# A change to a kernel

A Trainium2 kernel in raw Bass. Each change is traced through the code before it is run; then its result is given, and at the end why.

## The inputs

The reference program's inputs, by name, type and shape:

~~~text
x: float32 [4, 512, 128]
ctx_1024: float32 [4, 77, 128]
mask_1x1xSxS2_ik1: int32 [1, 1, 512, 77]
mask_BxS2_bf1: bool [4, 77]
L0_attn_W_charge: float32 [1, 128]
L0_attn_b_charge: float32 [1]
L0_attn_W_shell: float32 [64, 128]
L0_attn_b_shell: float32 [64]
L0_attn_omega: float32 [32, 64]
L0_attn_rff_bias: float32 [32]
L0_attn_W_combine: float32 [64, 320]
L0_attn_W_v: float32 [128, 128]
L0_attn_b_v: float32 [128]
L0_attn_W_out: float32 [128, 128]
L0_attn_b_out: float32 [128]
L0_attn_log_temp: float32 []
L0_xattn_w_q: float32 [128, 128]
L0_xattn_w_k: float32 [128, 128]
L0_xattn_w_v: float32 [128, 128]
L0_xattn_w_o: float32 [128, 128]
L0_ffn_W_r: float32 [128, 128]
L0_ffn_W_k: float32 [128, 128]
L0_ffn_W_v: float32 [128, 128]
L0_ffn_mu_r: float32 [128]
L0_ffn_mu_k: float32 [128]
L1_attn_w_qkv: float32 [384, 128]
L1_attn_w_proj: float32 [128, 128]
L1_attn_b_proj: float32 [128]
L1_xattn_W: float32 [128, 256]
L1_xattn_b: float32 [128]
L1_ffn_ln_g: float32 [128]
L1_ffn_ln_b: float32 [128]
L1_ffn_router_w: float32 [128, 8]
L1_ffn_up_W: float32 [8, 128, 512]
L1_ffn_up_b: float32 [8, 512]
L1_ffn_down_W: float32 [8, 512, 128]
L1_ffn_down_b: float32 [8, 128]
L1_ffn_spec0_W: float32 [2, 512, 512]
L1_ffn_spec0_b: float32 [2, 512]
L1_ffn_ln0_g: float32 [2, 512]
L1_ffn_ln0_b: float32 [2, 512]
L1_ffn_spec1a_W: float32 [2, 512, 256]
L1_ffn_spec1a_b: float32 [2, 256]
L1_ffn_spec1b_W: float32 [2, 256, 512]
L1_ffn_spec1b_b: float32 [2, 512]
L1_ffn_ln1_g: float32 [2, 512]
L1_ffn_ln1_b: float32 [2, 512]
L1_ffn_spec2_W: float32 [2, 512, 512]
L1_ffn_spec2_b: float32 [2, 512]
L2_attn_Wq: float32 [128, 128]
L2_attn_bq: float32 [128]
L2_attn_Wk: float32 [128, 128]
L2_attn_bk: float32 [128]
L2_attn_Wv: float32 [128, 128]
L2_attn_bv: float32 [128]
L2_attn_Wo: float32 [128, 128]
L2_attn_bo: float32 [128]
L2_xattn_g_x: float32 [128]
L2_xattn_b_x: float32 [128]
L2_xattn_g_l: float32 [128]
L2_xattn_b_l: float32 [128]
L2_xattn_w_q: float32 [128, 512]
L2_xattn_w_kv: float32 [128, 1024]
L2_xattn_w_out: float32 [512, 128]
L2_xattn_g_o: float32 [128]
L2_xattn_b_o: float32 [128]
L2_ffn_clip_x: float32 [1]
L2_ffn_clip_down: float32 [1]
L2_ffn_w_gate: float32 [352, 128]
L2_ffn_w_up: float32 [352, 128]
L2_ffn_w_down: float32 [128, 352]
L3_attn_w_qkv: float32 [384, 128]
L3_attn_w_proj: float32 [128, 128]
L3_xattn_Wq: float32 [128, 128]
L3_xattn_bq: float32 [128]
L3_xattn_Wk: float32 [128, 128]
L3_xattn_bk: float32 [128]
L3_xattn_Wv: float32 [128, 128]
L3_xattn_bv: float32 [128]
L3_xattn_Wo: float32 [128, 128]
L3_xattn_bo: float32 [128]
L3_ffn_router_w: float32 [8, 128]
L3_ffn_experts_bias: float32 [8]
L3_ffn_w1: float32 [8, 128, 256]
L3_ffn_w3: float32 [8, 128, 256]
L3_ffn_w2: float32 [8, 256, 128]
L3_ffn_sw1: float32 [1, 128, 256]
L3_ffn_sw3: float32 [1, 128, 256]
L3_ffn_sw2: float32 [1, 256, 128]
~~~

## The kernel

This version passes the check below. Parts that the changes do not touch are left out, as marked.

~~~python
from contextlib import ExitStack
import concourse.bass as bass
import numpy as np
from concourse import mybir
ALU = mybir.AluOpType
ACT = mybir.ActivationFunctionType
AX = mybir.AxisListType.X
F32 = mybir.dt.float32
BF16 = mybir.dt.bfloat16
I32 = mybir.dt.int32
U8 = mybir.dt.uint8
U32 = mybir.dt.uint32
P = 128
B, S, SC = 4, 512, 77
CP = 96
NT = S // P
# ... lines 17 to 20 left out
BT = B
NEG = -float(2 ** 100)
# ... lines 23 to 25 left out
class Count:
    def __init__(self, eng, sem):
        self.eng, self.sem, self.n = eng, sem, 0
# ... lines 29 to 31 left out
    def wait(self):
        self.eng.wait_ge(self.sem, self.n)
class Core:
    def __init__(self, nc, ctx):
        self.nc, self.ctx, self.used = nc, ctx, None
        self.PS = ctx.enter_context(nc.psum_tensor("PS", [P, 8, 512], F32))
        self.X = self.sb("X", [P, BT * NT, P])
# ... lines 39 to 46 left out
        self.causal_b = self.sb("causal_b", [P, P], BF16)[:, :]
        self.causalT_b = self.sb("causalT_b", [P, P], BF16)[:, :]
    def sb(self, name, shape, dt=F32):
        return self.ctx.enter_context(self.nc.sbuf_tensor(name, shape, dt))
    def xt(self, b):
        return self.XT[:, b, 1:S + 1]
    def stage(self, name, signals, body, also=()):
        nc = self.nc
        with ExitStack() as own:
            held = ExitStack()
            sems = [held.enter_context(nc.semaphore(f"{name}_{s}")) for s in signals + ["statted", "rooted", "xt_copied"]]
            *_, self.statted, self.rooted, self.copied = sems
            self.clear()
            outer, self.ctx = self.ctx, own
# ... lines 61 to 63 left out
            self.ctx = outer
# ... lines 65 to 81 left out
    def norm_half_stats(self, y, step, b, h):
        v = self.nc.vector
        if y is not None:
            step(v.tensor_tensor(self.R[:, b, h], y, self.X[:, b * NT + h.start:b * NT + h.stop, :], ALU.add))
# ... lines 86 to 95 left out
    def norm_half_apply(self, dve, normed, b, n, i):
# ... lines 97 to 100 left out
        for t in range(h.start, h.stop):
            v.tensor_scalar(self.X[:, b * NT + t, :], self.R[:, b, t, :], self.MV[:, b, t, 0:1], self.rstd[:, b, t:t + 1],
# ... lines 103 to 115 left out
    def norm_tensor(self, pe, normed, turned, b, n):
        for i, h in enumerate(HALVES):
            if n:
                pe.wait_ge(self.copied, 2 * n + i - 1)
            for t in range(h.start, h.stop):
                pe.wait_ge(normed, n * NT + t + 1)
                ins = self.nc.tensor.transpose(self.PS[:, 2 + i, t * P:(t + 1) * P], self.X[:, b * NT + t, :], self.ident)
# ... lines 123 to 128 left out
class Dispatch:
    TILES = B * S * 2 // P + 7
    def __init__(self, k, name, d, rows, placed):
# ... lines 132 to 142 left out
        self.expert_i = k.sb(name + "_expert_i", [P, T], I32)
# ... lines 144 to 146 left out
        self.place_i = k.sb(name + "_place_i", [P, 2 * N], I32)
        self.row_i = k.sb(name + "_row_i", [P, 2 * N], I32)
        self.tile_i = k.sb(name + "_tile_i", [P, 2 * N], I32)
# ... lines 150 to 157 left out
        self.to = k.sb(name + "_to", [P, T], U32)
# ... lines 159 to 163 left out
    def constants_vector(self, step):
        v = self.k.nc.vector
        step.eng.wait_ge(self.d["landed"], 16)
# ... lines 167 to 223 left out
    def spread_vector(self, step, tiled, spread):
# ... lines 225 to 228 left out
        step.eng.wait_ge(tiled, 1)
# ... lines 230 to 247 left out
    def list_vector(self, step, bank, known):
        v, T = self.k.nc.vector, self.TILES
        ids = bank[:, 0:T]
        step(v.tensor_scalar(self.shift[:, :], ids, float(B * S) + 0.5, -float(B * S), ALU.is_gt, ALU.mult))
# ... lines 252 to 263 left out
CAUSAL = (
    ('L', 0, 0, 0), ('L', 0, 0, 1), ('V', -1, 2, 1), ('A', 1, 0, 0), ('X', -1, 3), ('L', 0, 0, 2), ('A', 1, 1, 0), ('L', 0, 0, 3),
    ('A', 1, 2, 0), ('B', 0, 0, 0), ('F', -2), ('B', 0, 0, 1), ('A', 1, 2, 1), ('B', 0, 0, 2), ('A', 1, 3, 0), ('B', 0, 0, 3),
    ('B', 0, 1, 0), ('A', 1, 3, 1), ('X', 0, 0), ('P', 1), ('B', 0, 1, 1), ('B', 0, 1, 2), ('Q', 2, 1), ('V', -1, 3, 1), ('B', 0, 1, 3),
    ('B', 0, 2, 0), ('Q', 2, 0), ('B', 0, 2, 1), ('B', 0, 2, 2), ('K', 2, 0), ('V', 0, 0, 1), ('B', 0, 2, 3), ('X', 0, 1), ('B', 0, 3, 0),
    ('T', 1), ('X', 0, 2), ('K', 2, 1), ('B', 0, 3, 1), ('B', 0, 3, 2), ('V', 0, 1, 1), ('A', 2, 0, 1), ('B', 0, 3, 3), ('A', 2, 1, 1),
# ... lines 270 to 275 left out
FULL = (
    ('B', 0, 0, 0), ('B', 0, 0, 1), ('V', -1, 2, 2), ('B', 0, 0, 2), ('A', 1, 0, 0), ('B', 0, 0, 3), ('Q', 2, 0), ('B', 0, 1, 0),
    ('A', 1, 1, 1), ('B', 0, 1, 1), ('Q', 2, 1), ('A', 1, 2, 1), ('B', 0, 1, 2), ('B', 0, 1, 3), ('K', 2, 0), ('A', 1, 3, 0),
    ('B', 0, 2, 0), ('B', 0, 2, 1), ('A', 1, 3, 1), ('K', 2, 1), ('B', 0, 2, 2), ('P', 1), ('V', 0, 0, 2), ('A', 2, 0, 1), ('B', 0, 2, 3),
    ('B', 0, 3, 0), ('F', -2), ('T', 1), ('B', 0, 3, 1), ('B', 0, 3, 2), ('A', 2, 1, 0), ('B', 0, 3, 3), ('A', 2, 2, 0),
# ... lines 281 to 286 left out
def attention16(k, name, w, cross=None, mask=None, causal=False):
# ... lines 288 to 305 left out
    def projections(b):
        return [("J", b, i) for i in range(4 if causal else 3)] if b < BT else []
# ... lines 308 to 341 left out
    for m in range(NG if crossed else 0):
# ... lines 343 to 345 left out
        base += [("B", m, 0, 0)] + nxt[:1] + [("B", m, 0, 1)]
        base += [("T", m + 1)] if m + 1 < NG else []
        base += [("V", m - 1, 0, 1)] if m else []
        base += [("B", m, 0, 2)] + nxt[1:] + [("B", m, 0, 3)]
# ... lines 350 to 352 left out
    else:
        group, batch = (CAUSAL, CAUSAL_BATCH) if causal else (FULL, FULL_BATCH)
# ... lines 355 to 380 left out
    last_b = lambda m: ub["B", m, len(KT) - 1, HG - 1]
# ... lines 382 to 386 left out
    clips = {u[1:]: i + 1 for i, u in enumerate([u for u in order if u[0] == "X"])}
    home = lambda m, kt: HG * ((m * ROUND + kt) % sets)
    def body(block, projected, high_made, rest_made, middle_made, low_made, zeroed, v_taken, stack_ready, taken_a,
# ... lines 390 to 398 left out
        Mp = k.sb(name + "Mp", [P, 2, NT, P], BF16)
# ... lines 400 to 403 left out
        if causal:
# ... lines 405 to 413 left out
        def _(pe):
            pe.wait_ge(w["landed"], 16)
            mm = nc.tensor.matmul
            def emptied(u):
# ... lines 418 to 427 left out
                if kind == "K" and not causal:
# ... lines 429 to 439 left out
            for u in order:
# ... lines 441 to 485 left out
                elif kind == "A":
# ... lines 487 to 489 left out
                    if u == first_a[m]:
                        mine = [x for x in gathers(m) + (gathers(m - 1) if crossed and m % 2 else [])]
                        pe.wait_ge(taken_a, max(uq[x] for x in mine) + 1)
                        if not causal:
                            pe.wait_ge(taken_v, max(uk[x] for x in mine if x in uk) + 1)
                    pp = 2 * g + hp
                    if crossed:
                        for par in range(2):
                            for t in range(NT):
                                ins = mm(PS[:, bank + par, t * nk:(t + 1) * nk], QS[:, pp, t * P:(t + 1) * P], keys(m)[:, pp, par, :],
                                         start=True, stop=not mask, skip_group_check=True)
                            if mask:
                                ins = mm(PS[:, bank + par, 0:NT * nk], k.ident_b, mask[0].rearrange("p t n -> p (t n)"), start=False,
                                         stop=True, skip_group_check=True)
                    else:
                        kc = (qt + 1) * P if causal else nk
                        for par in range(2):
                            o = PS[:, bank + par, 0:kc]
                            ins = mm(o, QS[:, pp, qt * P:(qt + 1) * P], keys(m)[:, pp, par, 0:kc], start=True, stop=not causal)
                            if causal:
                                ins = mm(o[:, qt * P:kc], k.ident_b, k.causal_b, start=False, stop=True)
                    ins.then_inc(pair_ready, 1)
                elif kind == "T":
                    pe.wait_ge(max_split, m + 1)
                    for hp in range(2):
                        for qt in range(NT):
                            ins = mm(PS[:, bank + hp, qt * P:(qt + 1) * P], Mp[:, hp, qt, :], k.ident_b, start=True, stop=True)
                    ins.then_inc(pair_ready, 1)
                elif kind in "BL":
# ... lines 519 to 530 left out
                    q0 = kt * P if causal else 0
                    if kind == "L":
                        ins = mm(o, k.maxrows[:, par, :], QS[:, pp, :], start=True, stop=True)
                    else:
                        k0, kn = KT[kt]
                        o = o[0:kn, q0:S]
                        ins = mm(o, keys(m)[:, pp, par, k0:k0 + kn], QS[:, pp, q0:S], start=True, stop=not (mask or causal))
                        if mask:
                            ins = mm(o, k.ident_b[0:kn, 0:kn], mask[1], start=False, stop=True)
                        if causal:
                            ins = mm(o[:, 0:P], k.ident_b, k.causalT_b, start=False, stop=True)
                    ins.then_inc(s_ready, 1)
                elif kind == "V":
                    b = m // G
                    va = Va[:, b % 2]
                    for kt in range(u[2], u[2] + u[3]):
                        if m == 0 and kt == 0:
                            pe.wait_ge(zeroed, 4)
                        if kt == 0 and g == 0:
                            pe.wait_ge(v_taken, b + 1)
                            if causal:
                                pe.wait_ge(v_summed, b + 1)
                        if causal:
                            pe.wait_ge(clipped, clips[m, kt])
                        else:
                            pe.wait_ge(exp_done, ub["B", m, kt, HG - 1] + 1)
                        if kt == 0 and m >= 1:
                            pe.wait_ge(o_copied, m)
                        q0 = kt * P if causal else 0
                        if causal and kt == 1:
# ... lines 561 to 590 left out
                elif kind == "N":
                    b = u[1]
                    for t in range(NT):
                        pe.wait_ge(normed, b * NT + t + 1)
                        ins = nc.tensor.transpose(PS[:, own, t * P:(t + 1) * P], k.X[:, b * NT + t, :], k.ident)
                    ins.then_inc(turned, 1)
        @block.gpsimd
        def _(pool):
# ... lines 599 to 603 left out
            g.memset(Mp[:, :, :, :], 0.0).then_inc(zeroed, 1)
# ... lines 605 to 612 left out
        def _(act):
            for u in order:
# ... lines 615 to 627 left out
                elif kind in "QK":
# ... lines 629 to 643 left out
                    else:
                        if m >= G:
                            act.wait_ge(s_ready, last_b(m - G) + 1)
                        if causal:
# ... lines 648 to 651 left out
                elif kind in "BL":
# ... lines 653 to 662 left out
                    else:
# ... lines 664 to 666 left out
                        kn, q0 = KT[kt][1], kt * P if causal else 0
# ... lines 668 to 684 left out
        def _(dve):
# ... lines 686 to 690 left out
            for u in order:
                kind, m = u[0], u[1]
                g = m % G
                if kind == "J":
# ... lines 695 to 707 left out
                    if i == 2:
# ... lines 709 to 715 left out
                        if causal:
# ... lines 717 to 725 left out
                elif kind == "K" and not causal:
# ... lines 727 to 738 left out
                elif kind == "A":
# ... lines 740 to 746 left out
                    else:
                        kc = (qt + 1) * P if causal else nk
                        v.tensor_reduce(M[:, m % 2, qt, 2 * hp:2 * hp + 2], PS[:, bank:bank + 2, 0:kc], AX, ALU.max,
                                        negate=True).then_inc(pair_free, 1)
                elif kind == "P":
# ... lines 752 to 755 left out
                    if causal:
# ... lines 757 to 759 left out
                    high, middle, low = (Mp[:, :, :, 32 + i:P:64] for i in range(3))
# ... lines 761 to 772 left out
                elif kind == "X":
                    kt = u[2]
                    dve.wait_ge(exp_done, ub["B", m, kt, HG - 1] + 1)
                    e = E[:, home(m, kt):home(m, kt) + HG, kt * P:S]
                    v.scalar_tensor_tensor(e, e, 1.0, LB[:, m % 2, :, kt * P:S], ALU.min, ALU.max).then_inc(clipped, 1)
                elif kind == "F":
# ... lines 779 to 784 left out
                    if causal:
# ... lines 786 to 808 left out
CROSS = (
    (("O", -1, 0), ("F", -2), ("X", 0, 0, 0), ("O", -1, 1), ("X", 0, 0, 1), ("S", 1, 0), ("X", 0, 1, 0), ("X", 0, 1, 1), ("S", 1, 1)),
    {0: ((6, ("Q", 1)),), 1: ((0, ("Y", -1, 0)), (5, ("C", -1, 1)), (8, ("W", -1, 1)),), 2: ((4, ("Y", -1, 1)), (5, ("N", -1, 0)), (7, ("N", -1, 1)),), 3: ((4, ("C", 0, 0)), (7, ("W", 0, 0)),)},
)
def cross_attention(k, name, w, mask=None):
# ... lines 814 to 830 left out
    before = dict(zip(singles[1:], singles))
    def body(block, kb_ready, kb_made, ks_first, ks_rest, q_ready, q_taken, v_ready, v_taken, s_ready, maxed, shifted, exped, e_turned,
# ... lines 833 to 844 left out
        def _(pe):
            mm = nc.tensor.matmul
            pe.wait_ge(w["landed"], 16)
# ... lines 848 to 859 left out
            for u in order:
# ... lines 861 to 863 left out
                if kind == "K":
                    mm(PS[:, 5, 0:BT * SC], w["wk"], k.CT[:, :, :].rearrange("p b n -> p (b n)"), start=True, stop=True).then_inc(kb_ready, 1)
                elif kind == "V":
                    for b in range(BT):
                        o = PS[0:SC, 4, b * P:(b + 1) * P]
                        ins = mm(o, k.CT[:, b, :], w["wv"], start=True, stop=bias["bv"] is None)
# ... lines 870 to 874 left out
                elif kind == "S":
# ... lines 876 to 885 left out
                    for g in range(2):
                        if mask is not None:
                            mm(PS[:, 2 * (n % 2) + g, 0:CW], k.ident_b, mask[:, qt:qt + 1, :].broadcast_to([P, HG, SC]), start=True, stop=False,
                               skip_group_check=True)
                    for half in range(2):
                        for g in range(2):
                            c0, rows = qt * P + 64 * half, slice(64 * g, 64 * g + 64)
                            ins = mm(PS[64 * half:64 * half + 64, 2 * (n % 2) + g, 0:CW], Q[rows, b % 2, c0:c0 + 64],
                                     KS[rows, b, HG * p:HG * p + HG, :].rearrange("p j n -> p (j n)"), start=mask is None, stop=True,
                                     skip_group_check=True)
                    ins.then_inc(s_ready, 1)
                elif kind == "X":
# ... lines 898 to 945 left out
                elif kind == "N":
                    h = u[2]
                    for t in range(2):
                        pe.wait_ge(normed, b * NT + 2 * h + t + 1)
                        ins = nc.tensor.transpose(PS[:, 7, t * P:(t + 1) * P], k.X[:, b * NT + 2 * h + t, :], k.ident)
                    ins.then_inc(turned, 1)
        @block.gpsimd
        def _(pool):
# ... lines 954 to 957 left out
            pool.wait_ge(w["landed"], 16)
# ... lines 959 to 965 left out
        def _(act):
            act.wait_ge(w["landed"], 16)
            for u in order:
# ... lines 969 to 985 left out
                elif kind == "X":
# ... lines 987 to 1008 left out
        def _(dve):
            v = nc.vector
            step = Count(dve, steps)
            dve.wait_ge(w["landed"], 16)
# ... lines 1013 to 1036 left out
                elif kind == "W":
                    h = u[2]
                    dve.wait_ge(out_ready, 2 * b + h + 1)
                    k.norm_half_stats(PS[:, 7, 0:2 * P].rearrange("p (t d) -> p t d", d=P), step, b, HALVES[h])
                elif kind == "Y":
                    k.norm_half_apply(dve, normed, b, b, u[2])
# ... lines 1043 to 1049 stand in the diff
    C2 = float(np.float32(np.float32(2 * np.pi - C1).view(np.uint32) & np.uint32(0xFFFFF000)).astype(np.uint32).view(np.float32))
    C3 = float(2 * np.pi - C1 - C2)
    ROUND = 1.5 * 2 ** 23
    NS, NM = 64, 5
    WIDE = P + NS + 1
    def units(first, step):
# ... lines 1056 to 1058 left out
    pe_order = units("P0 T0 J0 X0 F0", "P1 A0 T1 M0 J1 S0 V0 X1 C0 W0 F1 N0")
    act_order = units("P0 T0 J0 X0 F0", "P1 T1 S0 J1 C0 X1 N0")
    dve_order = units("P0 T0 J0 X0 F0", "P1 A0 T1 M0 J1 X1 V0 W0 F1 Y0")
    pool_order = units("P0 T0 J0 X0 F0", "P1 Y0")
    def body(block, projected, sq_made, squared, scaled, charged, v_taken, shell_turned, shell_taken, angles, angled, waved, powered, multiplied, spread,
# ... lines 1064 to 1076 left out
        phiQ = k.sb("phiQ", [P, S])
        phiK = k.sb("phiK", [P, S])
        V0 = k.sb("V0", [P, 3, NT, P + 1])
        Mp = k.sb("Mp0", [P, NT, 65])
# ... lines 1081 to 1092 left out
        def _(pe):
            mm = nc.tensor.matmul
            pe.wait_ge(w["landed"], 16)
            for kind, b in pe_order:
# ... lines 1097 to 1119 left out
                elif kind == "X":
# ... lines 1121 to 1132 left out
                elif kind == "A":
# ... lines 1134 to 1136 left out
                    for qt in range(NT):
# ... lines 1138 to 1140 left out
                        mm(PS[:, 3 + qt, 0:kc], phiQ[:, qt * P:kc], phiK[:, 0:kc], start=True, stop=False)
                        mm(PS[:, 3 + qt, qt * P:kc], k.ident_b, k.causal_b, start=False, stop=True).then_inc(a_ready, 1)
                elif kind == "M":
                    pe.wait_ge(maxed, NT * (b + 1))
                    for qt in range(NT):
                        ins = nc.tensor.transpose(PS[0:65, 7, qt * P:(qt + 1) * P], Mp[:, qt, :], k.ident)
                    ins.then_inc(t_ready, 1)
                elif kind == "S":
                    pe.wait_ge(aug_done, b + 1)
                    for kt in range(NT):
                        q0 = kt * P
                        mm(PS[:, 3 + kt, q0:S], phiK[:, q0:q0 + P], phiQ[:, q0:S], start=True, stop=False)
                        mm(PS[:, 3 + kt, q0:q0 + P], k.ident_b, k.causalT_b, start=False, stop=True).then_inc(s_ready, 1)
                elif kind == "V":
                    for qt in range(NT):
                        pe.wait_ge(exp_done, NT * b + qt + 1)
                        o = PS[:, 7 if qt < 2 else 3, qt % 2 * 256:qt % 2 * 256 + P + 1]
                        for kt in range(qt + 1):
                            ins = mm(o, E[:, kt, qt * P:(qt + 1) * P], V0[:, b % 3, kt, :], start=(kt == 0), stop=(kt == qt))
# ... lines 1160 to 1171 left out
                elif kind == "N":
                    for t in range(NT):
                        pe.wait_ge(normed, b * NT + t + 1)
                        ins = nc.tensor.transpose(PS[:, 6, t * P:(t + 1) * P], k.X[:, b * NT + t, :], k.ident)
# ... lines 1176 to 1188 left out
        def _(act):
# ... lines 1190 to 1193 left out
            for kind, b in act_order:
                if kind == "P":
# ... lines 1196 to 1204 left out
                    nc.scalar.copy(tiles(V0[:, b % 3, :, 0:P]), PROJ[:, :, :, 0:P]).then_inc(v_taken, 1)
# ... lines 1206 to 1215 left out
                elif kind == "X":
# ... lines 1217 to 1232 left out
                elif kind == "N":
                    act.wait_ge(turned, b + 1)
                    nc.scalar.copy(k.xt(b), PS[:, 6, :]).then_inc(xt_made, 1)
                    finish_constants(act, None, b)
        @block.vector
        def _(dve):
            v = nc.vector
            step = Count(dve, steps)
            dve.wait_ge(w["landed"], 16)
            step(v.tensor_scalar(tc[:, 1:2], w["temp"], -1.0, None, ALU.mult))
            step.wait()
            v.tensor_tensor(tc[:, 0:1], w["temp"], tc[:, 1:2], ALU.max).then_inc(temp_abs, 1)
            step(v.tensor_scalar(tc[:, 3:4], w["temp"], 0.0, 0.1, ALU.max, ALU.add))
# ... lines 1246 to 1257 stand in the diff
                        dve.wait_ge(scaled, b)
                    dve.wait_ge(sq_made, b + 1)
                    v.tensor_reduce(ss[:, :], sq[:, :, :], AX, ALU.add).then_inc(squared, 1)
                elif kind == "T":
                    raw = PROJ[:, :, :, P:P + NS]
                    dve.wait_ge(v_taken, b + 1)
                    dve.wait_ge(rooted, 2 * b + 2)
# ... lines 1265 to 1270 stand in the diff
                        dve.wait_ge(waved, b)
                    step(v.tensor_tensor(th[:, :, :], PS[:, 0, 0:NT * NS].rearrange("p (t n) -> p t n", t=NT), over_tiles(w["rbias"]), ALU.add))
                    step.wait()
                    step(v.scalar_tensor_tensor(kk[:, :, :], th[:, :, :], 1.0 / (2 * np.pi), over_tiles(w["quarter"]), ALU.mult, ALU.add))
                    step.wait()
# ... lines 1276 to 1290 left out
                elif kind == "X":
# ... lines 1292 to 1297 left out
                elif kind == "F":
# ... lines 1299 to 1308 left out
                    step(v.memset(phiQ[64:65, :], 0.0))
                    v.scalar_tensor_tensor(phiQ[0:64, :], PS[0:64, 1, :], tc[0:64, 5:6], decay[:, 0, :], ALU.mult, ALU.mult)
                    step.wait()
                    v.tensor_tensor(phiK[0:64, :], PS[0:64, 1, :], decay[:, 1, :], ALU.mult).then_inc(phi_cut, 1)
                elif kind == "A":
                    if b:
                        dve.wait_ge(t_ready, b)
                    for qt in range(NT):
                        dve.wait_ge(a_ready, NT * b + qt + 1)
                        v.tensor_reduce(Mp[:, qt, 64:65], PS[:, 3 + qt, 0:(qt + 1) * P], AX, ALU.max, negate=True).then_inc(maxed, 1)
                elif kind == "M":
                    dve.wait_ge(t_ready, b + 1)
                    v.tensor_copy(phiQ[64:65, :], PS[64:65, 7, :]).then_inc(aug_done, 1)
# ... lines 1322 to 1335 left out
                elif kind == "Y":
                    k.norm_apply(dve, normed, b, b)
                    if b == 0:
                        finish_constants(None, dve, 0)
    k.stage("l0a", ["projected", "sq_made", "squared", "scaled", "charged", "v_taken", "shell_turned", "shell_taken", "angles", "angled", "waved", "powered",
# ... lines 1341 to 1343 left out
def mixing_ffn(k, w):
    nc, PS = k.nc, k.PS
    def body(block, scaled, mixed_r, mixed_k, r_ready, k_ready, rectified, gated, acted, kv_ready, gated_done, steps, normed, turned, om_made):
# ... lines 1347 to 1355 left out
        def _(pe):
            mm = nc.tensor.matmul
            pe.wait_ge(w["landed"], 16)
# ... lines 1359 to 1417 left out
        def _(dve):
            v = nc.vector
            step = Count(dve, steps)
            dve.wait_ge(w["landed"], 16)
# ... lines 1422 to 1451 left out
def context_sum(k, w):
    nc, PS = k.nc, k.PS
    def body(block, summed, out_ready, steps, normed, turned):
# ... lines 1455 to 1457 left out
        def _(pe):
            mm = nc.tensor.matmul
            pe.wait_ge(w["landed"], 16)
# ... lines 1461 to 1479 left out
        def _(dve):
            v = nc.vector
            step = Count(dve, steps)
            step(v.tensor_reduce(cs[:, :], k.CT[:, :, :], AX, ALU.add))
# ... lines 1484 to 1493 left out
def experts_one(k, w, d, weights, tails, tails_made, bias_rows, bias_in, fold, rows, placed, gathered, scattered, ahead):
# ... lines 1495 to 1500 left out
    def body(block, nx_stat, nx_root, nx_ready, rows_out, turned_x, affined, routed, shifted, exped, marked, counted, found, flagged,
# ... lines 1502 to 1595 left out
        def _(pe):
# ... lines 1597 to 1610 left out
            pe.wait_ge(w["landed"], 16)
            pe.wait_ge(fold["landed"], 16)
# ... lines 1613 to 1770 left out
        def _(act):
            act.wait_ge(w["landed"], 16)
            act.wait_ge(fold["landed"], 16)
# ... lines 1774 to 1841 left out
            for b in range(BT):
                lo = B * S + b * S
# ... lines 1844 to 1854 left out
        def _(dve):
# ... lines 1856 to 1859 left out
            for b in range(BT):
                x = k.X[:, b * NT:(b + 1) * NT, :]
# ... lines 1862 to 1867 left out
            for b in range(BT):
                x = k.X[:, b * NT:(b + 1) * NT, :]
# ... lines 1870 to 1987 left out
            for i in range(T + 1):
# ... lines 1989 to 2000 left out
                if i == 1:
                    dve.wait_ge(rows_out, 64)
                    v.tensor_tensor(k.R[:, :, :, :].rearrange("p b t d -> p (b t) d"), k.X[:, :, :], k.X[:, :, :], ALU.add).then_inc(doubled, 1)
# ... lines 2004 to 2025 left out
BLOCK = (("X", 0, 1), ("K", 2), ("S", 1, 0), ("C", -1), ("O", 0, 0), ("Q", 2), ("S", 1, 1), ("V", 1, 0), ("W", -1), ("O", 0, 1),
         ("Y", -1), ("X", 1, 0), ("V", 1, 1), ("N", -2))
def block_attention(k, w):
# ... lines 2029 to 2041 left out
    before = {u: singles[i - 2] if i >= 2 else None for i, u in enumerate(singles)}
    def body(block, bias_made, k_ready, q_ready, v_ready, k_taken, q_taken, v_taken, s_ready, maxed, shifted, exped, e_turned,
# ... lines 2044 to 2056 left out
        def _(pe):
            mm = nc.tensor.matmul
            pe.wait_ge(w["landed"], 16)
# ... lines 2060 to 2073 left out
            for u in order:
# ... lines 2075 to 2111 left out
                elif kind == "X":
# ... lines 2113 to 2143 left out
                elif kind == "N":
                    for t in range(NT):
                        pe.wait_ge(normed, b * NT + t + 1)
                        ins = nc.tensor.transpose(PS[:, own, t * P:(t + 1) * P], k.X[:, b * NT + t, :], k.ident)
# ... lines 2148 to 2157 left out
        def _(act):
            act.wait_ge(w["landed"], 16)
            for u in order:
# ... lines 2161 to 2195 left out
                elif kind == "X":
# ... lines 2197 to 2213 left out
        def _(dve):
            v = nc.vector
            step = Count(dve, steps)
            dve.wait_ge(w["landed"], 16)
# ... lines 2218 to 2256 left out
def latent_attention(k, w):
# ... lines 2258 to 2299 left out
    def body(block, stat, root, l_ready, projected, taken_a, taken_v, zeroed, a_ready, max_ready,
# ... lines 2301 to 2332 left out
        def _(pe):
            mm = nc.tensor.matmul
            pe.wait_ge(w["landed"], 16)
# ... lines 2336 to 2445 left out
        def _(act):
            act.wait_ge(w["landed"], 16)
# ... lines 2448 to 2503 left out
        def _(dve):
# ... lines 2505 to 2507 left out
            def misc(u):
                kind, b = u[0], u[1]
                x = k.X[:, b * NT:(b + 1) * NT, :]
# ... lines 2511 to 2552 left out
                elif kind == "X":
# ... lines 2554 to 2604 left out
def experts_two(k, w, d, weights, rows, placed, gathered, scattered, out):
# ... lines 2606 to 2611 left out
    def body(block, routed, lg_copied, pair_spread, exped, g_ready, silued, eo_done, d_ready, y_done, steps, normed, stored,
# ... lines 2613 to 2631 left out
        def _(sp):
            sp.dma_start(rows.rearrange("(n p) d -> p n d", p=P), k.X[:, :, :]).then_inc(rows_out, 16)
# ... lines 2634 to 2643 left out
            for b in range(BT):
                sp.wait_ge(normed, NT * (b + 1))
                sp.dma_start(out[b:b + 1].rearrange("o (t p) d -> p (o t) d", p=P), k.X[:, b * NT:(b + 1) * NT, :]).then_inc(stored, 16)
            sp.wait_ge(stored, 16 * BT)
        @block.tensor
        def _(pe):
# ... lines 2650 to 2689 left out
            pe.wait_ge(w["landed"], 16)
# ... lines 2691 to 2737 left out
        def _(act):
# ... lines 2739 to 2768 left out
            for b in range(BT):
                lo = B * S + b * S
# ... lines 2771 to 2778 left out
        def _(dve):
# ... lines 2780 to 2786 left out
            def shared_out(b):
                dve.wait_ge(d_ready, 2 * b + 2)
                y = PS[:, 7, :].rearrange("p (t d) -> p t d", t=NT)
                v.tensor_tensor(k.R[:, b], y, k.X[:, b * NT:(b + 1) * NT, :], ALU.add).then_inc(y_done, 1)
# ... lines 2791 to 2859 left out
def quantised_ffn(k, w, ahead):
# ... lines 2861 to 2875 left out
    def quantise_weights(block, exped, wq_done, t_ready, t_taken, part_max, all_max, zeroed, steps):
# ... lines 2877 to 2899 left out
        def _(act):
            act.wait_ge(w["landed"], 16)
# ... lines 2902 to 2905 left out
        def _(dve):
            v = nc.vector
            step = Count(dve, steps)
            dve.wait_ge(w["landed"], 16)
            v.tensor_reduce(sc[:, 5:6], k.X[:, :, :], mybir.AxisListType.XY, ALU.max, apply_absolute_value=True).then_inc(part_max, 1)
# ... lines 2911 to 2946 left out
    def gate_up(block, xq_done, x_turned, xq_taken, g_ready, silued, h_done, steps):
# ... lines 2948 to 2983 left out
        def _(dve):
            v = nc.vector
            step = Count(dve, steps)
            def cut(b):
# ... lines 2988 to 2990 left out
                x = k.X[:, b * NT:(b + 1) * NT, :].rearrange("p t d -> p (t d)")
# ... lines 2992 to 3086 left out
def decoder_kernel(nc, dram, places, out):
    with ExitStack() as ctx:
        def pack(own, kind, name):
            a = dram[f"{kind}_{name}"]
            t = own.enter_context(nc.sbuf_tensor(f"{kind}_{name}_sb", list(a.shape), F32))
            at = places[kind, name]
            w = {key: t[:, lo:lo + n] for key, (lo, n) in at.items()}
            w["landed"] = ctx.enter_context(nc.semaphore(f"landed_{kind}_{name}"))
            w["load"] = (t[:, :], a)
            return w
        k = Core(nc, ctx)
        const = pack(ctx, "cols", "const")
        k.ident, k.ones, k.l0 = (const[n] for n in ("ident", "ones", "l0"))
        k.decay = dram["decay"]
        k.m100, k.experts = const["l0"], const["experts"]
        k.CT = k.sb("CT", [P, BT, SC])
        k.CN = k.sb("CN", [SC, BT, P])
# ... lines 3104 to 3110 stand in the diff
        nb = P * dram["biases"].shape[1]
        biases = k.sb("biases", [P, nb], BF16)
        k.bias = {key: biases[:, at:at + n] for key, (at, n) in places["biases"].items()}
        def indirect(name):
            return [[ctx.enter_context(nc.semaphore(f"{name}_{what}{j}")) for j in range(n)] for what, n in (("gathered", 8), ("scattered", 4))]
        def load(eng, w):
            eng.dma_start(*w["load"], max_dma_last_dim=8192).then_inc(w["landed"], 16)
        l2f = pack(ctx, "cols", "l2f")
        l1f = pack(ctx, "cols", "l1f")
# ... lines 3120 to 3144 stand in the diff
                    load(sp, W[n])
                for late in (l1f, disp, l2f, fold1):
                    load(sp, late)
                sp.wait_ge(bias_split, 16 * len(BIAS_ROWS))
# ... lines 3149 to 3156 stand in the diff
            @block.gpsimd
            def _(pool):
                nc.gpsimd.memset(biases[:, :], 0.0).then_inc(zeroed, 1)
# ... lines 3160 to 3171 stand in the diff
                step = Count(dve, steps)
                step(v.memset(k.XT[:, :, 0:1], 0.0))
                step(v.memset(k.mhalf[:, :], -0.5))
                dve.wait_ge(bias_landed, 16)
                v.tensor_copy(bias_p[:, 0, :], bias_c[:, :]).then_inc(high_made, 1)
                dve.wait_ge(high_made, 1)
                step(v.tensor_tensor(bias_c[:, :], bias_c[:, :], bias_p[:, 0, :], ALU.subtract))
                step.wait()
                v.tensor_copy(bias_p[:, 1, :], bias_c[:, :]).then_inc(middle_made, 1)
                dve.wait_ge(middle_made, 1)
                v.tensor_tensor(bias_p[:, 2, :], bias_c[:, :], bias_p[:, 1, :], ALU.subtract).then_inc(low_made, 1)
# ... lines 3183 to 3206 stand in the diff
                dve.wait_ge(kmask_clear, 1)
                v.tensor_scalar(k.kmask_b[0:1, :, 0:SC], kmask_u[:, :, :], -1.0, -NEG, ALU.add, ALU.mult)
        with ExitStack() as one:
# ... lines 3210 to 3217 stand in the diff
            context_sum(k, W["l1x"])
        with ExitStack() as two:
            second = ["l2a", "l2x"]
            W = {n: pack(two, "cols", n) for n in second}
            def second_ahead(sp):
                for n in second:
                    load(sp, W[n])
            rows = nc.dram_tensor("mixed_rows", (B * S, P), F32).ap()
            placed = nc.dram_tensor("mixed_out", (2 * B * S + Dispatch.TILES * P, P), F32).ap()
            tails = nc.dram_tensor("mixed_tails", dram["tails1"].shape, F32).ap()
            bias_rows = nc.dram_tensor("mixed_biases", (3, 8 * S), BF16).ap()
            gathered, scattered = indirect("l1f")
            experts_one(k, l1f, disp, dram["experts1"], tails, dram["tails1"], bias_rows, dram["bias1"], fold1,
# ... lines 3231 to 3233 left out
        with ExitStack() as three:
# ... lines 3235 to 3239 left out
            outer = k.ctx
            with ExitStack() as own:
                k.ctx = own
                quantised_ffn(k, l2f, third_ahead)
            k.ctx = outer
            attention16(k, "l3a", W["l3a"], causal=True)
            cross_attention(k, "l3x", W["l3x"])
            rows = nc.dram_tensor("expert_rows", (B * S, P), F32).ap()
            placed = nc.dram_tensor("expert_out", (2 * B * S + Dispatch.TILES * P, P), F32).ap()
            gathered, scattered = indirect("l3f")
            experts_two(k, W["l3f"], disp, dram["experts3"], rows, placed, gathered, scattered, out)
        k.settle()
def stack_terms():
    terms = [(0, 0, 0), (0, 1, 8), (1, 0, 16), (1, 1, 24), (0, 2, 40), (2, 0, 48)]
# ... lines 3254 to 3256 left out
    for qpart, kpart, at in terms:
# ... lines 3258 to 3262 left out
    return np.concatenate([o.reshape(P, 6 * P), rows, own, aug[:, None]], 1).astype(np.float32)
# ... lines 3264 to 3266 left out
def chunks(w):
    return w.reshape(-1, P, w.shape[-1]).transpose(1, 0, 2).reshape(P, -1)
def dispatch_constants():
# ... lines 3270 to 3272 left out
    return dict(earlier=i[:, None] < i[None, :], iota=np.broadcast_to(i, (P, P)), ids=np.broadcast_to(P * n, (P, len(n))),
                one_up=i[:, None] + 1, dump=2 * B * S + 1 + i[:, None] + P * np.arange(Dispatch.TILES), full=np.broadcast_to(P * np.arange(16), (P, 16)),
                upto=np.broadcast_to((e[None, :] <= e[:, None]).reshape(1, 64), (P, 64)), experts=np.broadcast_to(e, (P, 8)))
# ... lines 3276 to 3279 left out
def packs(a):
# ... lines 3281 to 3290 left out
    cols["l0a"] = dict(wall=np.concatenate([a["L0_attn_W_v"].T, sh, a["L0_attn_W_charge"].T], 1),
# ... lines 3292 to 3298 left out
                       temp=np.broadcast_to(a["L0_attn_log_temp"].reshape(1, 1), (P, 1)))
# ... lines 3300 to 3333 left out
    return cols, {n: b.reshape(1, -1) for n, b in biases.items()}
def mixed_experts(a):
    f = "L1_ffn_"
    per = lambda x: x.reshape(-1, P).T
# ... lines 3338 to 3354 left out
    fold = dict(s1bT=np.concatenate([chunks(np.concatenate([a[f + "spec1b_W"][j].T, a[f + "spec1b_b"][j][:, None]], 1)) for j in range(2)], 1),
                down=np.concatenate([chunks(a[f + "down_W"][e]) for e in kinds1], 1),
                g1=per(a[f + "ln1_g"]), b1=per(a[f + "ln1_b"]), downb=first_row.reshape(P, 2 * P))
    return np.concatenate(weights), np.concatenate(tails), biases.reshape(P, 32), fold
def kernel(**inputs):
# ... lines 3360 to 3363 left out
    arrays, dram, places = lay_out(nc, a)
    out = nc.dram_tensor("out", (B, S, P), F32, kind="ExternalOutput").ap()
    decoder_kernel(nc, dram, places, out)
    r = run(nc, [arrays], core_ids=[0])
    return r.results[0]["out"]
def lay_out(nc, a):
    cols, biases = packs(a)
    i, t = np.arange(P), np.arange(S)
    later = np.where(i[None, :] > i[:, None], NEG, 0.0)
    decay = np.broadcast_to(np.stack([np.exp(-0.03 * t), np.exp(0.03 * t)]), (64, 2, S))
    mask = a["mask_1x1xSxS2_ik1"].reshape(S, SC)
# ... lines 3375 to 3381 stand in the diff
    arrays["experts1"], arrays["tails1"], arrays["bias1"], fold = mixed_experts(a)
    places = {}
    def put(packed):
        at, where = 0, {}
        for key, w in packed.items():
            where[key] = (at, w.shape[1])
            at += w.shape[1]
        return where, np.concatenate([np.asarray(w, np.float32) for w in packed.values()], 1)
    for name, parts in cols.items():
        places["cols", name], arrays["cols_" + name] = put(parts)
    places["biases"], row = put(biases)
    places["cols", "fold1"], arrays["cols_fold1"] = put(fold)
    for n in ("experts1", "tails1", "bias1"):
        arrays[n] = arrays[n].astype(np.float32)
    arrays["biases"] = np.pad(row[0], (0, -row.shape[1] % P)).reshape(P, -1)
    arrays = {n: np.ascontiguousarray(x) for n, x in arrays.items()}
    dram = {n: nc.dram_tensor("in_" + n, x.shape, mybir.dt.from_np(x.dtype), kind="ExternalInput").ap() for n, x in arrays.items()}
    return {"in_" + n: x for n, x in arrays.items()}, dram, places
~~~

## The check

Each version is built for the chip and then run in the instruction-level simulator with its race detector on. The run must end, and the outputs must be finite and agree with the reference within bounds. A version can fail by a data race, a semaphore race, a deadlock, NaN or inf, wrong values, a read of memory that it has not written, or a refusal by the build. The simulator fills memory that was never written with NaN and refuses most reads of bytes that still belong to an earlier tile. The race detector takes semaphore waits and drains, with what follows from them, as order. Queue order serves between TensorE's matmuls and transposes, except in the row-tile case below; on another engine it does not order a compute instruction's write after an earlier compute instruction's read, whatever the distance. It also counts as data races, when nothing orders them, two engines on one PSUM bank and 32-partition quadrant, reads included; two matmuls from different row tiles of one tiling mode into one bank and quadrant; and two Pool instructions in which different Q7 cores both read or both write the same 16 partitions, the cores being counted from each operand's start partition. A wait on an engine's compute instruction covers its earlier compute instructions. Most reads of SBUF or PSUM bytes last written under another tensor's name are refused, padding included.

## Change 1, to the kernel above

~~~diff
--- before.py
+++ after.py
@@ -1043,7 +1043,7 @@
     k.stage(name, ["kb_ready", "kb_made", "ks_first", "ks_rest", "q_ready", "q_taken", "v_ready", "v_taken", "s_ready", "maxed", "shifted",
                    "exped", "e_turned", "et_taken", "o_ready", "o_copied", "o_turned", "c_done", "c_turned", "c_taken", "out_ready", "steps", "normed", "turned",
                    "zeroed", "xt_made"], body)
-def charge_attention(k, w, finish_constants):
+def charge_attention(k, w, causal_constants, finish_constants):
     nc, PS = k.nc, k.PS
     PI = float(np.nextafter(np.float32(np.pi), np.float32(0)))
     C1 = 6.28125
@@ -1246,12 +1246,14 @@
             step(v.memset(Qm[:, :, 0:1], 1.0))
             step(v.memset(tp[:, :, NM, :], 0.0))
             step(v.memset(snT[NS:P, :], 0.0))
-            step(v.memset(Mp[:, :, :], 0.0))
-            step(v.memset(phiQ[64:P, :], 0.0))
-            step(v.memset(phiK[64:P, :], 0.0))
-            step(v.memset(V0[:, :, :, P:P + 1], 1.0))
-            step.wait()
-            step(v.memset(phiK[64:65, :], 1.0))
+            def clear_rest():
+                step(v.memset(Mp[:, :, :], 0.0))
+                step(v.memset(phiQ[64:P, :], 0.0))
+                step(v.memset(phiK[64:P, :], 0.0))
+                step(v.memset(V0[:, :, :, P:P + 1], 1.0))
+                step.wait()
+                step(v.memset(phiK[64:65, :], 1.0))
+                causal_constants(dve)
             for kind, b in dve_order:
                 if kind == "P":
                     if b:
@@ -1265,6 +1267,8 @@
                     if b:
                         dve.wait_ge(shell_turned, b)
                     v.tensor_tensor(tiles(sn[:, :, :]), raw, tiles(ss[:, :].unsqueeze(2).broadcast_to([P, NT, NS])), ALU.mult).then_inc(scaled, 1)
+                    if b == 0:
+                        clear_rest()
                 elif kind == "J":
                     dve.wait_ge(angles, b + 1)
                     if b:
@@ -3104,7 +3108,7 @@
         mask_b = k.sb("mask_b", [P, NT, SC], BF16)
         kmask_u = k.sb("kmask_u", [1, BT, SC], U8)
         k.kmask_b = k.sb("kmask_b", [P, BT, CP], BF16)
-        mask_landed = ctx.enter_context(nc.semaphore("mask_landed"))
+        causal_landed = ctx.enter_context(nc.semaphore("causal_landed"))
         k.gather = k.sb("gather", [P, H // 2, 2, 3, P], BF16)
         k.maxrows = k.sb("maxrows", [P, 2, P], BF16)
         k.isaug = k.sb("isaug", [P, 1])
@@ -3120,25 +3124,30 @@
         fold1 = pack(ctx, "cols", "fold1")
         disp = pack(ctx, "cols", "disp")
         landed = ctx.enter_context(nc.semaphore("inputs_landed"))
-        x_landed = ctx.enter_context(nc.semaphore("x_landed"))
+        x_landed = [ctx.enter_context(nc.semaphore(f"x_landed{b}")) for b in range(BT)]
+        mask_made = ctx.enter_context(nc.semaphore("mask_made"))
         kmask_clear = ctx.enter_context(nc.semaphore("kmask_clear"))
         def setup(block, bias_landed, high_made, middle_made, low_made, bias_split, zeroed, steps, turned):
             PS = k.PS
             nw = dram["biases"].shape[1]
             bias_c = k.sb("bias_c", [P, nw])
             bias_p = k.sb("bias_p", [P, 3, nw], BF16)
-            mask_i = k.sb("mask_i", [P, NT, SC], I32)
-            causal = k.sb("causal", [P, 2, P])
+            def load_x(eng, b):
+                eng.dma_start(k.X[:, b * NT:(b + 1) * NT, :], dram["x"][b]).then_inc(x_landed[b], 16)
             @block.sync
             def _(sp):
                 load(sp, const)
-                sp.dma_start(k.X[:, :, :], dram["x"].rearrange("o (t p) d -> p (o t) d", p=P)).then_inc(x_landed, 16)
-                sp.dma_start(causal[:, :, :], dram["causal"]).then_inc(mask_landed, 16)
+                load_x(sp, 0)
+                load_x(sp, 1)
                 load(sp, W["l0a"])
                 sp.wait_ge(zeroed, 1)
                 for i, (row, made) in enumerate(zip(BIAS_ROWS, (high_made, middle_made, low_made))):
                     sp.wait_ge(made, 1)
                     sp.dma_start(biases[row:row + 1, :], bias_p[:, i, :]).then_inc(bias_split, 16)
+                for b in range(BT):
+                    sp.wait_ge(x_landed[b], 16)
+                sp.wait_ge(W["l0a"]["landed"], 16)
+                sp.dma_start(causal[:, :, :], dram["causal"]).then_inc(causal_landed, 16)
                 sp.dma_start(k.CN[:, :, :], dram["ctx"].rearrange("o s d -> s o d")).then_inc(landed, 16)
                 sp.dma_start(kmask_u[:, :, :], dram["kmask"].rearrange("o u s -> u o s")).then_inc(landed, 16)
                 for n in first[1:]:
@@ -3149,8 +3158,8 @@
             @block.tensor
             def _(pe):
                 pe.wait_ge(const["landed"], 16)
-                pe.wait_ge(x_landed, 16)
                 for b in range(BT):
+                    pe.wait_ge(x_landed[b], 16)
                     for t in range(NT):
                         ins = nc.tensor.transpose(PS[:, b, t * P:(t + 1) * P], k.X[:, b * NT + t, :], k.ident)
                     ins.then_inc(turned, 1)
@@ -3160,12 +3169,14 @@
             @block.scalar
             def _(act):
                 act.dma_start(bias_c[:, :], dram["biases"]).then_inc(bias_landed, 16)
-                act.dma_start(mask_i[:, :, :], dram["mask"]).then_inc(mask_landed, 16)
-                act.dma_start(terms[:, :], dram["terms"]).then_inc(landed, 16)
-                act.dma_start(k.CT[:, :, :], dram["ctxT"].rearrange("o p s -> p o s")).then_inc(landed, 16)
+                load_x(act, 2)
+                load_x(act, 3)
                 for b in (0, 2):
                     act.wait_ge(turned, b + 1)
                     nc.scalar.copy(k.xt(b), PS[:, b, :])
+                act.dma_start(terms[:, :], dram["terms"]).then_inc(landed, 16)
+                act.dma_start(mask_i[:, :, :], dram["mask"]).then_inc(landed, 16)
+                act.dma_start(k.CT[:, :, :], dram["ctxT"].rearrange("o p s -> p o s")).then_inc(landed, 16)
             @block.vector
             def _(dve):
                 v = nc.vector
@@ -3183,24 +3194,25 @@
                 dve.wait_ge(const["landed"], 16)
                 for o, i in ((k.ident_b, "ident"), (k.ones_b, "ones")):
                     step(v.tensor_copy(o, const[i]))
-                dve.wait_ge(mask_landed, 32)
-                step(v.tensor_copy(k.causal_b, causal[:, 0, :]))
-                step(v.tensor_copy(k.causalT_b, causal[:, 1, :]))
-                step(v.tensor_scalar(mask_b[:], mask_i[:], 0, -1.0, ALU.not_equal, ALU.add))
-                step.wait()
-                step(v.tensor_scalar(mask_b[:], mask_b[:], -NEG, None, ALU.mult))
                 for b in (1, 3):
                     dve.wait_ge(turned, b + 1)
                     v.tensor_copy(k.xt(b), PS[:, b, :])
+        def causal_constants(dve):
+            dve.wait_ge(causal_landed, 16)
+            nc.vector.tensor_copy(k.causal_b, causal[:, 0, :])
+            nc.vector.tensor_copy(k.causalT_b, causal[:, 1, :])
         def finish_constants(act, dve, part):
             if act and part == 0:
-                act.wait_ge(landed, 64)
+                act.wait_ge(landed, 80)
             if act:
                 for pp in (2 * part, 2 * part + 1):
                     nc.scalar.mul(k.gather[:, pp].rearrange("p c i m -> p (c i m)"), terms[:, 0:6 * P], terms[:, 8 * P + pp:8 * P + pp + 1])
             if dve:
                 v = nc.vector
-                dve.wait_ge(landed, 64)
+                dve.wait_ge(landed, 80)
+                v.tensor_scalar(mask_b[:], mask_i[:], 0, -1.0, ALU.not_equal, ALU.add).then_inc(mask_made, 1)
+                dve.wait_ge(mask_made, 1)
+                v.tensor_scalar(mask_b[:], mask_b[:], -NEG, None, ALU.mult)
                 v.tensor_copy(k.isaug[:, :], terms[:, -1:])
                 v.tensor_copy(k.maxrows[:, :, :].rearrange("p a m -> p (a m)"), terms[:, 6 * P:8 * P])
                 v.memset(k.kmask_b[:, :, :], 0.0).then_inc(kmask_clear, 1)
@@ -3210,8 +3222,10 @@
             first = ["l0a", "l0x", "l0f", "l1a", "l1x"]
             W = {n: pack(one, "cols", n) for n in first}
             terms = one.enter_context(nc.sbuf_tensor("terms", [P, 6 * P + 2 * P + H // 2 + 1], F32))
+            mask_i = one.enter_context(nc.sbuf_tensor("mask_i", [P, NT, SC], I32))
+            causal = one.enter_context(nc.sbuf_tensor("causal", [P, 2, P], F32))
             k.stage("setup", ["bias_landed", "high_made", "middle_made", "low_made", "bias_split", "zeroed", "steps", "turned"], setup)
-            charge_attention(k, W["l0a"], finish_constants)
+            charge_attention(k, W["l0a"], causal_constants, finish_constants)
             cross_attention(k, "l0x", W["l0x"], mask_b[:, :, :])
             mixing_ffn(k, W["l0f"])
             attention16(k, "l1a", W["l1a"])
@@ -3375,7 +3389,7 @@
     f = "L3_ffn_"
     experts3 = np.concatenate([a[f + "w1"], a[f + "w3"], a[f + "w2"].reshape(8, 2, P, P).transpose(0, 2, 1, 3).reshape(8, P, 2 * P)], 2)
     kmask = a["mask_BxS2_bf1"].view(np.uint8)
-    arrays = {"x": a["x"], "ctx": a["ctx_1024"], "ctxT": a["ctx_1024"].transpose(0, 2, 1),
+    arrays = {"x": a["x"].reshape(B, NT, P, P).transpose(0, 2, 1, 3), "ctx": a["ctx_1024"], "ctxT": a["ctx_1024"].transpose(0, 2, 1),
               "causal": np.stack([later, later.T], 1).astype(np.float32), "decay": decay.astype(np.float32), "terms": stack_terms(),
               "mask": mask.reshape(NT, P, SC).transpose(1, 0, 2),
               "kmask": kmask.reshape(B, 1, SC), "experts3": experts3.reshape(8 * P, 6 * P)}
~~~

### Trace

1. The hunks, in order.
   - `charge_attention` gains the parameter `causal_constants`.
   - The memsets of `Mp`, `phiQ[64:P]`, `phiK[64:P]`, the `V0` ones column and `phiK[64:65]`, with their `step.wait()`, move into `clear_rest()`, which ends with `causal_constants(dve)`. It is called once, at the end of DVE unit T0.
   - `mask_landed` becomes `causal_landed`. `x_landed` becomes four semaphores, and `mask_made` is new.
   - `mask_i` and `causal` move from setup's scope to the scope `one`.
   - SP loads X batches 0 and 1, ACT loads 2 and 3. SP issues `causal` after waits on X and l0a. ACT issues `terms`, `mask_i` and `CT` after its copies.
   - PE waits per batch. DVE in setup loses the mask and causal work.
   - `finish_constants` waits for 80 and makes `mask_b`.
   - The host array `x` is laid out again.

2. Do the new X shapes and values agree? `a["x"].reshape(B, NT, P, P).transpose(0, 2, 1, 3)` gives (4, 128, 4, 128), indexed [b, p, t, d]. `dram["x"][b]` is [128, 4, 128], and `k.X[:, b*NT:(b+1)*NT, :]` has the same shape. Token t*128+p of batch b goes to partition p, column b*4+t, which is what the old rearrange gave. `np.ascontiguousarray` follows. The values hold.

3. Is each X read after its load? PE waits `x_landed[b]` at 16 for b = 0, 1, 2, 3, one DMA per semaphore, so no partial count from another DMA can satisfy a wait. The Trainium skill's DMA page warns about two DMAs in flight sharing one semaphore; that is avoided here. DVE waits `turned` at 2 and 4, and 4 comes after all four PE waits, so later DVE reads of X inherit the order. ACT waits `turned` at 1 and 3 for banks 0 and 2. Each bank b is written by PE and read by one engine after its count, while PE goes on in another bank.

4. Can setup deadlock? SP issues const, X0, X1 and l0a, then waits for `zeroed` (Pool memset) and for the three made counts. DVE makes those after `bias_landed`, issued first on ACT. SP then waits for `x_landed[0..3]`; ACT issues 2 and 3 before any wait of its own. The l0a load is already issued. Nothing SP waits for depends on `causal`. DVE waits `causal_landed` only in the next stage, so even an end-of-stage barrier closes no cycle.

5. Does `landed` reach 80? SP issues `CN` and `kmask_u`, ACT issues `terms`, `mask_i` and `CT`: 5 × 16 = 80. Both waits ask for the full 80, so no partial sum is trusted. Other printed increments to it: none. `causal_landed` gets 16 from one DMA and is waited at 16.

6. Are `mask_i` and `causal` alive when DMAs land after setup ends? Both come from `one.enter_context`, beside `terms`, before the stage call. The closures find them by name: `setup` no longer assigns them and runs after they are bound. They occupy 4·77·4 = 1232 and 2·128·4 = 1024 bytes per partition, and stay through `one`. The total cannot be formed from the printed lines; growth is small.

7. What did the removed wait at the head of DVE's loop protect? It covered `tc`, `Qm`, `tp` and `snT[NS:P]`. P0 on DVE only reduces `sq` into `ss`; T0 up to `scaled` reads `raw` and `ss` and writes `sn`. None of those are the memset tensors. Then `clear_rest` makes four memsets and `step.wait()`, whose count includes all the earlier steps. J0 comes after it.

8. Do other engines meet the early memsets in order? The printed lines do not show PE's T0 or its reads of `snT`. The transpose of `sn` needs `scaled`, which stands after `snT`, `tp` and `Qm` memsets on DVE, and a wait on an engine's compute instruction covers its earlier compute instructions. A read of `snT` follows from that transpose, so it inherits the order.

9. Who touches the late-cleared tensors before T0's end? ACT's P0 writes `V0[..., 0:P]`, while the memset writes column P: disjoint bytes. `phiQ[0:64]` and `phiK[0:64]` are written in F0, later on DVE. In `clear_rest`, `phiK[64:P]` is finished by `step.wait()` before `phiK[64:65]` gets 1.0. F0's memset of `phiQ[64:65]` follows a completed `phiQ[64:P]`. `Mp[:, qt, 64:65]` is written in A0, also after that wait. The write-after-write pairs all close.

10. Is PE ordered after `k.causal_b`, whose copies carry no increment? PE's A0 reads `phiQ` and `phiK`; the last write is F0's `v.tensor_tensor(phiK[0:64...]).then_inc(phi_cut, 1)`, after the two copies on DVE. PE's lines 1134 to 1136 are left out, but A0 cannot read `phiK` without being behind that instruction, directly or through another wait. S0 adds `aug_done`, later still on DVE, and that covers `causalT_b`. The `phiK` row of ones is covered likewise. For V0, PE waits `exp_done`, which follows scores issued after `aug_done`, so the ones column is ordered.

11. Is `mask_b` computed correctly? DVE's Y0 waits 80, then int32 `not_equal` 0 gives 0 or 1, plus -1 gives 0 or -1 in bf16, and `.then_inc(mask_made, 1)` with `wait_ge(mask_made, 1)` comes before the in-place multiply by 2^100. That is the former formula with a wait of its own, and `finish_constants(None, dve, 0)` runs only for b == 0. The skill's Vector engine page warns that the pipeline drain does not make a same-engine read-after-write safe; the explicit wait meets this. The multiply stands before `kmask_clear`'s memset, whose wait covers it, and its first reader is PE in the next stage, l0x.

12. Do setup's tail and the semaphore clears still hold? The last `step` is now the `ones_b` copy, with no step wait after it. In the old code the `mask_b` multiply was also a final unwaited step, so a clear ordered by the left-out stage lines has the same form; those lines are unseen. `bias_p` is released after `sp.wait_ge(bias_split, ...)`. Four more semaphores exist; the total cannot be formed, though the longest printed signal list leaves room.

13. Weighing. Nothing printed is broken. The riskiest new access is PE's read of `k.causal_b` in A0, closed by `then_inc(phi_cut, 1)` behind the copies; the unseen PE waits and the end of the stage are the residual risk. The forecast is a pass.

Verdict before the run: it passes the check (chance of passing: 86 in 100).

### Result

The version passed the check. It also gave the right result on a Trainium2 chip.

## Why change 1 passed

A near version read memory that it had not written, or went out of bounds:

~~~text
RuntimeError: Attempt to read data for sbuf tensor causal_b (id: 15) accessed memory that's uninitialized
~~~

From that version to this one (the hunks that bear on the fault; 2 others are left out):

~~~diff
--- before.py
+++ after.py
@@ -1254,4 +1254,5 @@
                 step.wait()
                 step(v.memset(phiK[64:65, :], 1.0))
+                causal_constants(dve)
             for kind, b in dve_order:
                 if kind == "P":
@@ -3108,4 +3109,5 @@
         kmask_u = k.sb("kmask_u", [1, BT, SC], U8)
         k.kmask_b = k.sb("kmask_b", [P, BT, CP], BF16)
+        causal_landed = ctx.enter_context(nc.semaphore("causal_landed"))
         k.gather = k.sb("gather", [P, H // 2, 2, 3, P], BF16)
         k.maxrows = k.sb("maxrows", [P, 2, P], BF16)
@@ -3146,5 +3148,5 @@
                     sp.wait_ge(x_landed[b], 16)
                 sp.wait_ge(W["l0a"]["landed"], 16)
-                sp.dma_start(causal[:, :, :], dram["causal"]).then_inc(landed, 16)
+                sp.dma_start(causal[:, :, :], dram["causal"]).then_inc(causal_landed, 16)
                 sp.dma_start(k.CN[:, :, :], dram["ctx"].rearrange("o s d -> s o d")).then_inc(landed, 16)
                 sp.dma_start(kmask_u[:, :, :], dram["kmask"].rearrange("o u s -> u o s")).then_inc(landed, 16)
@@ -3196,7 +3198,11 @@
                     dve.wait_ge(turned, b + 1)
                     v.tensor_copy(k.xt(b), PS[:, b, :])
+        def causal_constants(dve):
+            dve.wait_ge(causal_landed, 16)
+            nc.vector.tensor_copy(k.causal_b, causal[:, 0, :])
+            nc.vector.tensor_copy(k.causalT_b, causal[:, 1, :])
         def finish_constants(act, dve, part):
             if act and part == 0:
-                act.wait_ge(landed, 96)
+                act.wait_ge(landed, 80)
             if act:
                 for pp in (2 * part, 2 * part + 1):
@@ -3204,8 +3210,6 @@
             if dve:
                 v = nc.vector
-                dve.wait_ge(landed, 96)
+                dve.wait_ge(landed, 80)
                 v.tensor_scalar(mask_b[:], mask_i[:], 0, -1.0, ALU.not_equal, ALU.add).then_inc(mask_made, 1)
-                v.tensor_copy(k.causal_b, causal[:, 0, :])
-                v.tensor_copy(k.causalT_b, causal[:, 1, :])
                 dve.wait_ge(mask_made, 1)
                 v.tensor_scalar(mask_b[:], mask_b[:], -NEG, None, ALU.mult)
~~~

The most fragile point is the first use of `k.causal_b`. `dve_order` is "P0 T0 J0 X0 F0", then "P1 A0 ... F1 Y0", and PE's A0 runs `mm(PS[:, 3 + qt, qt * P:kc], k.ident_b, k.causal_b, ...)`. With the copies out of setup, they must precede that matmul on DVE. The call `causal_constants(dve)` at the end of `clear_rest()`, in unit T0, puts them there behind `dve.wait_ge(causal_landed, 16)`. Unit F0's `.then_inc(phi_cut, 1)` on the last `phiK` write follows on the same engine, and a wait on it covers the copies. PE's own wait in A0 is left out; that it rests on this write is likely.

The near version had the copies in `finish_constants`, which DVE calls only at Y0, after A0 and even S0's `aug_done`. PE therefore read the tensor before any write: "sbuf tensor causal_b ... uninitialized". The message names the tensor, not the reader; A0's matmul is the likely one.

Giving `causal` its own semaphore also lets DVE wait for it alone, and leaves five DMAs on `landed`: 5 × 16 = 80, the value both waits ask for. The rule deciding the case comes from the check and the message: bytes must be written before they are read.

The trace in hindsight. The forecast was right. Step 10 decided it: the copies stand ahead of the `phi_cut` increment, and PE's A0 comes after. Recounted: 1232 and 1024 bytes for the moved tensors, 80 for `landed`, and six semaphores added against two removed, so four more. Step 10 rested partly on PE's left-out lines in A0, step 8 on its unseen reads of `snT`, and step 12 on the unseen stage tail and the semaphore total; the pass settles these for the simulator, and the reported correct chip result agrees.

To carry over. When the writes of a constant move from a setup stage into a later one, find its first reader in each engine's unit order, and check that the writes precede an increment which that reader waits for.
